# A change to a kernel

A Trainium2 kernel in raw Bass. Each change is traced through the code before it is run; then its result is given, and at the end why.

## The inputs

The reference program's inputs, by name, type and shape:

~~~text
x: float32 [6250, 256]
src: int32 [100000]
dst: int32 [100000]
edge_type_16: int32 [100000]
L0_gnn_relvectors: float32 [16, 256]
L0_gnn_w_ih: float32 [768, 256]
L0_gnn_w_hh: float32 [768, 256]
L0_gnn_b_ih: float32 [768]
L0_gnn_b_hh: float32 [768]
L0_ffn_sW1: float32 [256, 256]
L0_ffn_sb1: float32 [256]
L0_ffn_sW2: float32 [256, 128]
L0_ffn_sb2: float32 [128]
L0_ffn_sW3: float32 [128, 256]
L0_ffn_sb3: float32 [256]
L0_ffn_eW1: float32 [4, 256, 128]
L0_ffn_eb1: float32 [4, 128]
L0_ffn_eW2: float32 [4, 128, 64]
L0_ffn_eb2: float32 [4, 64]
L0_ffn_eW3: float32 [4, 64, 256]
L0_ffn_eb3: float32 [4, 256]
L0_ffn_gW: float32 [256, 4]
L0_ffn_gb: float32 [4]
L1_gnn_W: float32 [256, 256]
L1_gnn_b: float32 [256]
L1_ffn_Wr: float32 [256, 8]
L1_ffn_br: float32 [8]
L1_ffn_ln_g: float32 [8, 256]
L1_ffn_ln_b: float32 [8, 256]
L1_ffn_W1: float32 [8, 256, 1024]
L1_ffn_b1: float32 [8, 1024]
L1_ffn_W2: float32 [8, 1024, 256]
L1_ffn_b2: float32 [8, 256]
~~~

## The kernel

This version passes the check below. Parts that the changes do not touch are left out, as marked.

~~~python
from contextlib import ExitStack
import concourse.bass as bass
from concourse import mybir
F32 = mybir.dt.float32
F16 = mybir.dt.float16
FR = mybir.dt.float32r
I32 = mybir.dt.int32
ALU = mybir.AluOpType
ACT = mybir.ActivationFunctionType
AX = mybir.AxisListType.X
ds = bass.ds
P = 128
# ... lines 13 to 25 left out
CHUNKS = EP * EJ
U = 4
M = 8
MH = 8
LANDED = 4
BLOCKS = CHUNKS // U
PASS = -(-(BLOCKS + M) // M) * M
SPAN = 1024
KCOLS = (1 + PASS) * U
# ... lines 35 to 54 left out
def program(nc, a, out):
    assert NT == GROUPS * GW + 1 and EP * EJ * P >= NE and BLOCKS % LANDED == 0 and BLOCKS % 2 == 0 and M == MH and PASS % M == 0
    def narrow(value, low, high):
        return nc.s_assert_within(value, low, high, skip_runtime_bounds_check_because=LOOP)
    with ExitStack() as ctx:
        def sem(name):
            return ctx.enter_context(nc.semaphore(name))
# ... lines 62 to 64 left out
        free_after = nc.dram_tensor("free_after", (NT, PASS), I32).ap()
# ... lines 66 to 89 left out
        srcT = sb("srcT", [P, CHUNKS], I32, graph)
        windows = sb("windows", [1, 3 * NT], I32, graph)
        passes = sb("passes", [1, 1], I32, graph)
        frees = sb("frees", [1, PASS], I32, graph)
# ... lines 94 to 105 left out
        def settled(eng):
            eng.sem_inc(waits_passed, 1)
# ... lines 108 to 134 left out
        def ln_variance(dve, chain, var_ready, w, w0, stats_, mean_var_):
            settled(dve)
# ... lines 137 to 139 left out
            settled(dve)
# ... lines 141 to 163 left out
        def layer_buffers(n, where):
            return (sb(f"rows{n}", [P, M * U, (PITCH, ROW)[n]], F16, where),
                    sb(f"onehot{n}", [P, MH * U, P], F16, where), sb(f"spare{n}", [P, 1], F32, where),
# ... lines 167 to 212 left out
        upto, upto_i, base_i, free_i = (hot_words[:, k * PASS:(k + 1) * PASS] for k in range(4))
        upto_i, base_i, free_i = (v.bitcast(I32) for v in (upto_i, base_i, free_i))
        at_block = hot_words[:, 4 * PASS:6 * PASS].rearrange("p (k d) -> p k d", d=PASS)
# ... lines 216 to 256 left out
        with nc.Block() as block:
# ... lines 258 to 285 left out
            def _(pool):
# ... lines 287 to 291 left out
                nc.gpsimd.iota(upto_i[:, :], pattern=[[1, PASS]], base=0, channel_multiplier=0).then_inc(iotas, 1)
                nc.gpsimd.iota(base_i[:, :], pattern=[[1, PASS]], base=MH - M + 1, channel_multiplier=PASS).then_inc(iotas, 1)
# ... lines 294 to 373 left out
            def _(dve):
# ... lines 375 to 380 left out
                for edge in (slice(0, U), slice(U + CHUNKS, KCOLS)):
# ... lines 382 to 411 left out
                for n in range(3):
                    dst = (dstT, srcT, typeT)[n]
                    c0 = 0 if n == 1 else U
# ... lines 415 to 426 left out
                chain.link(nc.vector.tensor_single_scalar(coli[0:NT, 2:4], coli[0:NT, 0:2], U.bit_length() - 1,
# ... lines 428 to 454 left out
                chain.link(nc.vector.scalar_tensor_tensor(top, nth, float(PASS), last, ALU.mult, ALU.add))
                chain.link(nc.vector.tensor_scalar(top[:, 0:1], top[:, 0:1], 0.0, None, ALU.max))
                top = scan(top, first, ALU.max)
                chain.link(nc.vector.tensor_scalar(last, nth, float(PASS), 1.0, ALU.mult, ALU.subtract))
                chain.link(nc.vector.tensor_tensor(last, last, bump, ALU.mult))
                chain.link(nc.vector.tensor_tensor(top[:, 0:NT - 1], top[:, 0:NT - 1], last[:, 1:NT], ALU.max))
                chain.link(nc.vector.tensor_scalar(top[:, NT - 1:NT], nth[:, NT - 1:NT], float(PASS), float(BLOCKS - 1),
# ... lines 462 to 469 left out
                chain.link(nc.vector.tensor_scalar(last, nth, -float(PASS), 1.0, ALU.mult, ALU.add))
# ... lines 471 to 474 left out
                chain.link(nc.vector.scalar_tensor_tensor(bump[:, 1:NT], nth[:, 1:NT], -float(PASS), top[:, 0:NT - 1],
# ... lines 476 to 485 left out
                nc.vector.tensor_tensor(free_i[0:NT, :], bank[7][0:NT, 2 * P:2 * P + PASS], base_i[0:NT, :],
# ... lines 487 to 512 left out
                for c in range(C):
                    turned += 1
                    dve.wait_ge(raw_turned, turned)
                    nc.vector.tensor_scalar(gcnT[:, c, :], bank[(turned - 1) % 6][:, 0:D], 1.0 / SCALE, None,
                                            ALU.mult).then_inc(raw_copied, 1)
                chain.link(nc.vector.tensor_tensor(brz[:, :], bih[:, 0:4], bhh[:, 0:4], ALU.add))
                chain.end()
                variance_chain, rstd_chain = Chain(dve, "variance_chain", 1), Chain(dve, "rstd_chain", 1)
                dve.wait_ge(x_loaded, 16)
                dve.wait_ge(x_tail_loaded, 16)
                def stages(g, w, buffers):
                    stats_, mean_var_, stdev_, rstd_, h4_, part_ = buffers
                    def variance():
                        variance_chain.begin(g)
                        ln_variance(dve, variance_chain, s_var, w, g * GW, stats_, mean_var_)
                    def normalise():
                        rstd_chain.begin(g)
                        ln_rstd_(dve, rstd_chain, s_std, g, w, stdev_, rstd_)
                        nc.vector.tensor_copy(ln_mean[:, ds(g * GW, w)], mean_var_[:, 0:w, 0])
                        nc.vector.tensor_scalar(ln_rstd[:, ds(g * GW, w)], rstd_[:, 0:w], 1.0 / SCALE, None, ALU.mult)
                        dve.wait_ge(s_hi, TURN_CREDIT + 2 * g - 2)
                        ln_apply(g * GW, w, h4_, mean_var_, rstd_).then_inc(s_h, 1)
                    def first_rest():
                        dve.wait_ge(s_h, g + 1)
                        for half, lo, k in halves(w):
                            dve.wait_ge(s_hi, TURN_CREDIT + 2 * g + half + 1)
                            nc.vector.tensor_tensor(part_[:, lo:lo + k, D:2 * D], h4_[:, lo:lo + k, :],
                                                    part_[:, lo:lo + k, 0:D], ALU.subtract).then_inc(s_lo, 1)
                    return [variance, normalise, first_rest]
                table1_groups(dve, stages)
            @block.tensor
            def _(pe):
                pe.wait_ge(consts_ready, 7)
                for n in range(3):
                    pe.wait_ge(edges_float, n + 1)
                    for half in range(2):
                        j0, k = (0, 4) if half == 0 else (4, 3)
                        for j in range(k):
                            j_ = EJ - 1 - (j0 + j)
                            last = nc.tensor.matmul(bank[2 * n + half][:, j * EP:(j + 1) * EP],
                                                    edge_f[n][0:EP, j_ * P:(j_ + 1) * P], mirror[0:EP, :],
                                                    start=True, stop=True, skip_group_check=True)
                        last.then_inc(edges_turned, 1)
                pe.wait_ge(lohi_ready, 1)
                for n in range(2):
                    last = nc.tensor.transpose(bank[6][0:NT, n * EP:(n + 1) * EP], lohi[0:EP, n, :],
                                               ident[0:EP, 0:EP])
                last.then_inc(lohi_turned, 1)
                pe.wait_ge(col_ready, 1)
                for n in range(2):
                    last = nc.tensor.matmul(bank[7][0:1, n * NT:(n + 1) * NT], col[0:NT, 5 + n:6 + n], ident[0:NT, 0:NT],
                                            start=True, stop=True)
                last.then_inc(row_ready, 1)
                pe.wait_ge(col_ready, 2)
                for n, row in enumerate((3, 4)):
                    last = nc.tensor.matmul(bank[7][0:NT, 2 * NT + n:2 * NT + n + 1], tables[0:1, row, :], ones[0:1, 0:1],
                                            start=True, stop=True)
                last.then_inc(row_ready, 1)
                pe.wait_ge(col_ready, 3)
                for n in range(2):
                    last = nc.tensor.matmul(bank[7][0:NT, 2 * P:2 * P + PASS], on_pass[0:NT, n, :], at_block[0:NT, n, :],
                                            start=n == 0, stop=n == 1)
                last.then_inc(row_ready, 1)
                pe.wait_ge(loads_done, 16 * weights["loads"])
                pe.wait_ge(edges_copied, 6)
                turned = 0
                for n, blocks in enumerate((6, 6, 2)):
                    for c in range(C):
                        for j0 in range(0, blocks, 4):
                            k = min(4, blocks - j0)
                            if turned >= 6:
                                pe.wait_ge(raw_copied, turned - 5)
                            for j in range(k):
                                last = nc.tensor.transpose(bank[turned % 6][:, j * P:(j + 1) * P],
                                                           wraw[n][:, j0 + j, c * P:(c + 1) * P], ident[:, :])
                            last.then_inc(raw_turned, 1)
                            turned += 1
        setup.close()
        class Gather:
            def __init__(self, name, table, with_types):
# ... lines 593 to 598 stand in the diff
                self.hot = sem(name + "_onehot_ready")
                self.done = sem(name + "_window_done")
                self.evacuated = sem(name + "_window_evacuated")
        def window_first(eng, t):
            return eng.value_load(windows[0:1, ds(t, 1)], min_val=0, max_val=NT * PASS)
        def ring(eng, n, blocks):
            return narrow(eng.snap((n % blocks) * U), 0, (blocks - 1) * U)
        def pool_chunks(pool, q):
            count = pool.value_load(passes[0:1, 0:1], min_val=1, max_val=NT)
            with pool.Fori(0, count) as p:
# ... lines 609 to 617 stand in the diff
                    settled(pool)
# ... lines 619 to 634 stand in the diff
                with dve.If(blocks > MH):
                    dve_onehots_of(dve, q, t, MH, blocks)
            else:
                dve_onehots_of(dve, q, t, 0, dve.value_load(early[0:1, ds(t, 1)], min_val=1, max_val=MH))
        def dve_onehots_of(dve, q, t, j0, j1):
            opening = window_first(dve, t)
            before = dve.snap(opening + t)
            first = narrow(dve.value_load(windows[0:1, ds(t + 2 * NT, 1)]), 0, PASS)
            base = tbase[:, ds(t, 1)]
            if q.with_types:
                types = rows[:, :, :].rearrange("p s (c r) -> p (s c) r", r=RELS)
            def block_onehots(j):
                n = dve.snap(before + j)
                k = narrow(dve.snap((first + j) * U), 0, KCOLS - U)
                slot = ring(dve, n, MH)
                dve.wait_ge(q.used, n + 1)
                last = nc.vector.scalar_tensor_tensor(
                    onehot[:, ds(slot, U), :], iota_row[:, :].unsqueeze(1).to_broadcast([P, U, P]), base,
                    dstT[:, ds(k, U)].unsqueeze(2).to_broadcast([P, U, P]), ALU.add, ALU.is_equal)
                if q.with_types:
                    first_use = 1 if j0 > 0 or isinstance(t, int) and t == 0 else (j + (MH - 1)) // MH
                    at = dve.snap(ring(dve, dve.snap(opening + j), M) * (PITCH // RELS) + (PITCH // RELS - 1) - first_use)
                    at = narrow(at, 0, ((M - 1) * U + 1) * (PITCH // RELS) - 1)
                    last = nc.vector.tensor_tensor(
                        types[:, ds(at, U, PITCH // RELS), :],
                        iota_row[:, 0:RELS].unsqueeze(1).to_broadcast([P, U, RELS]),
                        typeT[:, ds(k, U)].unsqueeze(2).to_broadcast([P, U, RELS]), ALU.is_equal)
                last.then_inc(q.hot, 1)
            with dve.Fori(j0, j1) as j:
                block_onehots(j)
        def pe_window(pe, q, t, acc):
            first = window_first(pe, t)
            blocks = pe.value_load(windows[0:1, ds(t + NT, 1)], min_val=1, max_val=PASS + 1)
            ring_rows, hots = (ring_[:, :, :].rearrange("p s d -> p (s d)") for ring_ in (rows, onehot))
            width = D + RELS if q.with_types else D
            nc.tensor.matmul(acc[:, 0:width], zlhs, zrhs[:, 0:width], start=True, stop=False, skip_group_check=True)
            with pe.Fori(0, blocks) as j:
                m = pe.snap(first + j)
                n = pe.snap(m + t)
                slot, hot_slot = ring(pe, m, M), ring(pe, n, MH)
                row0 = narrow(pe.snap(slot * q.pitch), 0, (M - 1) * U * q.pitch)
                hot0 = narrow(pe.snap(hot_slot * P), 0, (MH - 1) * U * P)
                pe.wait_ge(q.hot, n + 1)
                pe.wait_ge(q.rows_ready, m + 1)
                for s in range(U):
                    hot = hots[:, ds(hot0 + s * P, P)]
                    for at, cols in ((0, D), (D, width)):
                        last = nc.tensor.matmul(acc[:, 0:cols], hot, ring_rows[:, ds(row0 + (s * q.pitch + at), cols)],
                                                start=False, stop=False, skip_group_check=True)
                last.then_inc(q.used, 1)
            nc.tensor.matmul(acc[:, 0:RELS], zlhs, zrhs[:, 0:RELS], start=False, stop=True,
                             skip_group_check=True).then_inc(q.done, 1)
        def pe_windows(pe, q, g, i, banks):
            t = first_window(g) + i
            only = isinstance(g, int) and g == 0
            if q.with_types and i == GW - 1:
                pe.wait_ge(q.evacuated, first_window(g) + 1)
            if not q.with_types and not (isinstance(t, int) and t < GW):
                pe.wait_ge(q.evacuated, t + 1 - GW)
            if not q.with_types and only:
                i = GW - 1
            pe_window(pe, q, t, banks[i])
        def router_buffers(name, where):
            f = {k: sb(f"{name}_{k}", [P, GW, E1], F32, where) for k in ("lg", "ex", "p", "c", "eq1", "eq2", "p2")}
            f.update({k: sb(f"{name}_{k}", [P, GW], F32, where) for k in ("m", "m1", "m2", "i", "s", "w1", "w2", "e")})
            return f
        def router_logits(f, chain, logits, bias, w, experts):
            lg = f["lg"][:, 0:w, 0:experts]
            chain.link(nc.vector.tensor_tensor(lg, logits.rearrange("p (t e) -> p t e", e=experts),
                                               bias[:, :].unsqueeze(1).to_broadcast([P, w, experts]), ALU.add))
            chain.link(nc.vector.tensor_reduce(f["m"][:, 0:w], lg, AX, ALU.max))
            m = f["m"][:, 0:w].unsqueeze(2).to_broadcast([P, w, experts])
            return nc.vector.tensor_tensor(lg, lg, m, ALU.subtract)
        def router_choice(f, chain, w, experts):
            def wide(v):
                return v[:, 0:w].unsqueeze(2).to_broadcast([P, w, experts])
            ex, p, c, eq1, eq2, p2 = (f[k][:, 0:w, 0:experts] for k in ("ex", "p", "c", "eq1", "eq2", "p2"))
            index = ts_idx[:, 0:w, 0:experts]
            chain.link(nc.vector.tensor_reduce(f["s"][:, 0:w], ex, AX, ALU.add))
            chain.link(nc.vector.reciprocal(f["s"][:, 0:w], f["s"][:, 0:w]))
# ... lines 715 to 808 left out
        def turn(g, w, b0, b1, ready, done, pe):
            pe.wait_ge(S[ready], g + 1)
# ... lines 811 to 1428 left out
        def expert_ready(eng):
            def ready(b, e, pair):
                eng.wait_ge(X["weights_ready"], e * 2 + 2)
                eng.wait_ge(X["first_small_loaded"], 16 * SMALL)
                eng.wait_ge(X["small_loaded"], e * (16 * SMALL) + CREDIT)
            return ready
# ... lines 1435 to 1440 left out
        with nc.Block() as block:
            @block.sync
            def _(sp):
                sp.sem_inc(X["small_loaded"], CREDIT)
                load_raw(sp, 1)
                with sp.Fori(0, E1 // 2) as pair:
                    for b in range(2):
                        e = pair * 2 + b
                        sp.wait_ge(X["expert_done"], e + CREDIT)
                        settled(sp)
                        def next_small():
                            sp.wait_ge(X["weights_ready"], e * 2 + 4)
                            settled(sp)
# ... lines 1454 to 1458 left out
            def _(pool):
# ... lines 1460 to 1466 left out
                def shift_to(n, at):
                    shift.begin(n + 1)
                    pool.wait_ge(X["y_ready"], n * SUB + 1)
                    settled(pool)
                    for newer, older in ((to_mid[:, :], to_old), (to_new[:, :], to_mid), (to_list[:, at], to_new)):
                        shift.link(nc.gpsimd.tensor_copy(older[:, :], newer))
                        settled(pool)
                def load(n, at):
                    pool.wait_ge(X["xs_turned"], n + CREDIT)
                    settled(pool)
                    nc.gpsimd.tensor_copy(rows_of[:, :], from_list[:, at]).then_inc(X["rows_known"], 1)
                    pool.wait_ge(X["rows_known"], n + 1)
                    settled(pool)
                    for s in range(SUB):
                        nc.gpsimd.indirect_dma_start(
                            out=xs[:, s, :], out_offset=None, in_=normal,
                            in_offset=bass.IndirectOffsetOnAxis(rows_of[:, s:s + 1], axis=0)).then_inc(X["xs_loaded"], 16)
                def store(n):
                    for s in range(SUB):
                        pool.wait_ge(X["y_ready"], n * SUB + s + 1)
                        settled(pool)
                        nc.gpsimd.indirect_dma_start(
                            out=results, out_offset=bass.IndirectOffsetOnAxis(to_old[:, s:s + 1], axis=0),
                            in_=ys[:, s, :], in_offset=None).then_inc(X["y_out"], 16)
# ... lines 1491 to 1670 left out
~~~

## The check

Each version is built for the chip and then run in the instruction-level simulator with its race detector on. The run must end, and the outputs must be finite and agree with the reference within bounds. A version can fail by a data race, a semaphore race, a deadlock, NaN or inf, wrong values, a read of memory that it has not written, or a refusal by the build. The simulator fills memory that was never written with NaN and refuses most reads of bytes that still belong to an earlier tile.

## Change 1, to the kernel above

~~~diff
--- before.py
+++ after.py
@@ -593,6 +593,7 @@
                 self.table, self.with_types = table, with_types
                 self.pitch = PITCH if with_types else ROW
                 self.landed = [sem(f"{name}_rows_landed{m}") for m in range(LANDED)]
+                self.last_landed = [sem(f"{name}_last_row_landed{m}") for m in range(2)]
                 self.rows_ready = sem(name + "_rows_ready")
                 self.frees = sem(name + "_frees")
                 self.used = sem(name + "_used")
@@ -609,9 +610,14 @@
                 pool.dma_start(frees[:, :], free_after[ds(p, 1), :]).then_inc(q.frees, 16)
                 pool.wait_ge(q.frees, p * 16 + 16)
                 settled(pool)
+                def landed_but_last(i):
+                    share = 16 * U if i % 2 == 0 else 16 * (U - 1)
+                    pool.wait_ge(q.landed[i % LANDED], p * (BLOCKS // LANDED * share) + (i // LANDED + 1) * share)
+                    settled(pool)
                 def ready(i, blocks):
-                    pool.wait_ge(q.landed[i % LANDED],
-                                 p * (BLOCKS // LANDED * 16 * U) + (i // LANDED + 1) * (16 * U))
+                    landed_but_last(i)
+                    if i % 2 == 1:
+                        pool.wait_ge(q.last_landed[i // 2 % 2], p * (BLOCKS // LANDED * 16) + (i // LANDED + 1) * 16)
                     pool.sem_inc(q.rows_ready, blocks)
                 def free(i):
                     pool.wait_ge(q.used, pool.value_load(frees[0:1, i:i + 1], min_val=1, max_val=NT * (PASS + 1) + MH))
@@ -619,16 +625,18 @@
                 free(0)
                 for i in range(BLOCKS):
                     for s in range(U):
-                        if i % 2 == 1 and s == U // 2:
+                        if i > 0 and s == (U // 2 if i % 2 == 1 else 1):
                             ready(i - 1, 1)
                         k = i * U + s
+                        landing = q.last_landed[i // 2 % 2] if i % 2 == 1 and s == U - 1 else q.landed[i % LANDED]
                         nc.gpsimd.indirect_dma_start(
                             out=rows[:, k % (M * U), 0:ROW], out_offset=None, in_=q.table,
-                            in_offset=bass.IndirectOffsetOnAxis(srcT[:, k:k + 1], axis=0)).then_inc(q.landed[i % LANDED], 16)
+                            in_offset=bass.IndirectOffsetOnAxis(srcT[:, k:k + 1], axis=0)).then_inc(landing, 16)
                     if i + 1 < BLOCKS:
                         free(i + 1)
-                    if i % 2 == 1:
-                        ready(i, 1 if i < BLOCKS - 1 else 1 + PASS - BLOCKS)
+                    if i % 2 == 1 and i + 1 < BLOCKS:
+                        landed_but_last(i)
+                ready(BLOCKS - 1, 1 + PASS - BLOCKS)
         def dve_onehots(dve, q, t, late):
             if late:
                 blocks = dve.value_load(windows[0:1, ds(t + NT, 1)], min_val=1, max_val=PASS + 1)
~~~

### Trace

1. The hunks, in order.
 - Hunk 1: `Gather` gains `last_landed`, two semaphores per object.
 - Hunk 2: a new `landed_but_last(i)`, with `share` 64 for even blocks and 48 for odd ones. `ready(i, blocks)` now calls it, and for odd `i` also waits on `q.last_landed[i // 2 % 2]`.
 - Hunk 3, first part: `ready(i - 1, 1)` now runs for every `i > 0`, at `s == 2` when `i` is odd and at `s == 1` when `i` is even. The fourth gather of an odd block increments `last_landed` in place of `landed`.
 - Hunk 3, second part: the end of an odd block calls `landed_but_last(i)` instead of `ready(i, ...)`, and one `ready(BLOCKS - 1, 1 + PASS - BLOCKS)` follows the block loop.
 - No tile, PSUM bank, shape or gather index changes.

2. Do the increments on `landed` match the waits? `LANDED` is 4, so `i % 4` has the parity of `i`, and each of the four semaphores serves blocks of one parity only.
 - `landed[0]` serves blocks 0, 4, 8..., four gathers each, 64 a block. The wait for block 0 in pass 0 is 64, for block 4 it is 128.
 - `landed[1]` serves blocks 1, 5, 9.... With `s == U - 1` diverted, three gathers add 48. The waits are 48, 96, 144.
 - Per pass each semaphore gets `BLOCKS // LANDED` blocks. The assertion `BLOCKS % LANDED == 0` makes this exact, so the base `p * (BLOCKS // LANDED * share)` is the sum of all former passes. The counts agree.

3. Does `last_landed` agree too? Odd blocks 1, 3, 5, 7 give `i // 2 % 2` = 0, 1, 0, 1. Block 1 waits for (0+1)*16 = 16 on index 0. Block 5 waits for (1+1)*16 = 32 on index 0. Block 3 waits for 16 and block 7 for 32, both on index 1. Each index gets one increment of 16 per four blocks, hence `BLOCKS // LANDED * 16` per pass, which is the base used. The landing expression and the wait use the same index.

4. Can a wait be met by a different set of increments? The Trainium skill's DMA page warns that two DMAs in flight on one semaphore can fill each other's count, so an intermediate value does not say which bytes landed.
 - `landed_but_last(1)` asks for 48 on `landed[1]`, when gathers 4, 5 and 6 are the only increments ever issued to it. Gather 7 is outstanding but increments `last_landed[0]`, so it cannot supply a part of the 48. Full arrival is needed.
 - The next user of `landed[1]` is block 5, issued after `ready(1, 1)` at block 2, `s == 1`.
 - The next user of `last_landed[0]` is gather 23 of block 5, also after `ready(1, 1)` has waited for 16.
 - For even blocks, block 0 is waited in full at block 1, `s == 2`, before block 4 increments `landed[0]`.
 - The separate semaphore is what makes the partial wait sound.

5. And across passes? The last odd block `BLOCKS - 1` skips the inner call because `i + 1 < BLOCKS` is false. `ready(BLOCKS - 1, ...)` then waits for both its 48 and its 16. It is indented inside `with pool.Fori(0, count) as p:`, so it runs each pass. Block `BLOCKS - 2` is even and was waited at `s == 2` of the last block; block `BLOCKS - 3` was waited at `s == 1` of block `BLOCKS - 2`. Every gather of pass `p` has landed before pass `p + 1` begins.

6. Is the total on `rows_ready` kept? `ready(0..BLOCKS-2, 1)` gives `BLOCKS - 1` increments of 1, then the final one adds `1 + PASS - BLOCKS`. The sum is `PASS`. The order is still block order: block 1 at `i=2`, block 2 at `i=3`, block 3 at `i=4`. The tensor side waits `pe.wait_ge(q.rows_ready, m + 1)`, so count `m + 1` still means block `m` has landed.

7. Does any path publish an odd block with its last gather pending? The bare `landed_but_last(i)` contains only a wait and `settled(pool)`; `pool.sem_inc(q.rows_ready, blocks)` stands after the `if i % 2 == 1` wait. The fourth slot cannot be read early. The increment sits on Pool's sequencer after Pool's own wait on that DMA's full semaphore, and no Pool compute result is being announced by it.

8. Deadlock: does a `free` now wait on a block not yet published?
 - Before, at odd `i`, `free(i + 1)` ran with blocks through `i - 1` published, since `ready(i)` came after it. Now the same: `ready(i - 1)` ran at `s == 2`.
 - At even `i`, `free(i + 1)` formerly ran with `i - 1` published at the end of the previous block. Now `i - 1` is published at `s == 1`, still ahead of `free(i + 1)` at the end of block `i`. For `i = 0` nothing was published either way.
 - Publication of an odd block slips only behind one gather issue. That gather, the first of block `i + 1`, has its slot released by `free(i + 1)` already. The lines forming `free_after` are partly left out, but each call's threshold and the published prefix are the same as before. No new edge closes a cycle.

9. Slot overlap: can gather 8 (block 2, `s = 0`) hit a slot in flight while gather 7 is pending? The slots are `k % 32`: 8 against 7. With M = 8, block 8 reuses block 0's slots only after `free(8)`. The old writes to those slots landed and were published through block 6 by then. No overlap arises.

10. Descriptors outstanding: formerly at most four gathers of an even block plus two of the next, six. Now one leftover plus one, published down to one, then three more give four, then two give six. The peak is still six, so ring pressure does not grow.

11. Neighbours on Pool: the bare wait is followed by `settled(pool)`, then a gather. In `ready` the first wait is followed by `settled(pool)`, the second by `sem_inc`. No two waits become adjacent. The repeated `landed[i % LANDED]` wait is already satisfied and harmless. The gather's operands are unchanged and legal for Pool; `srcT` is the same source.

12. Semaphore budget: two more per `Gather`, against the 256 on the core, of which some are reserved. The number of objects and other semaphores is left out, so the total cannot be formed; the growth is small. Whether omitted code resets `landed` by list is not printed either.

13. Weighing: no printed line yields a fault. The riskiest access is the tensor engine's read of slot 3 of an odd block, filled by the gather on `last_landed`. It is closed by `pool.wait_ge(q.last_landed[i // 2 % 2], ...)` ahead of `pool.sem_inc(q.rows_ready, blocks)`, with the one-in-flight argument of step 4. The remaining risk is the unseen semaphore total. The forecast is that the version passes.

Verdict before the run: it passes the check (chance of passing: 88 in 100).

### Result

The version passed the check. It also gave the right result on a Trainium2 chip.

## Why change 1 passed

A near version failed with a semaphore race:

~~~text
SemaphoreRace: Pool (I-805) waits for semaphore $130 g1_rows_landed1 >= 48, which can be met by Pool (I-775) (incremented it to 16), Pool (I-778) (incremented it to 32), Pool (I-787) (incremented it to 48) and also by Pool (I-778) (incremented it to 32), Pool (I-787) (incremented it to 48), Pool (I-790) (incremented it to 64): on hardware the wait may pass after either.
~~~

From that version to this one:

~~~diff
--- before.py
+++ after.py
@@ -594,4 +594,5 @@
                 self.pitch = PITCH if with_types else ROW
                 self.landed = [sem(f"{name}_rows_landed{m}") for m in range(LANDED)]
+                self.last_landed = [sem(f"{name}_last_row_landed{m}") for m in range(2)]
                 self.rows_ready = sem(name + "_rows_ready")
                 self.frees = sem(name + "_frees")
@@ -610,14 +611,15 @@
                 pool.wait_ge(q.frees, p * 16 + 16)
                 settled(pool)
+                def landed_but_last(i):
+                    share = 16 * U if i % 2 == 0 else 16 * (U - 1)
+                    pool.wait_ge(q.landed[i % LANDED], p * (BLOCKS // LANDED * share) + (i // LANDED + 1) * share)
+                    settled(pool)
                 def ready(i, blocks):
-                    pool.wait_ge(q.landed[i % LANDED],
-                                 p * (BLOCKS // LANDED * 16 * U) + (i // LANDED + 1) * (16 * U))
+                    landed_but_last(i)
+                    if i % 2 == 1:
+                        pool.wait_ge(q.last_landed[i // 2 % 2], p * (BLOCKS // LANDED * 16) + (i // LANDED + 1) * 16)
                     pool.sem_inc(q.rows_ready, blocks)
                 def free(i):
                     pool.wait_ge(q.used, pool.value_load(frees[0:1, i:i + 1], min_val=1, max_val=NT * (PASS + 1) + MH))
-                    settled(pool)
-                def paced(i):
-                    pool.wait_ge(q.landed[i % LANDED],
-                                 p * (BLOCKS // LANDED * 16 * U) + i // LANDED * (16 * U) + 16 * (U - 1))
                     settled(pool)
                 free(0)
@@ -627,11 +629,12 @@
                             ready(i - 1, 1)
                         k = i * U + s
+                        landing = q.last_landed[i // 2 % 2] if i % 2 == 1 and s == U - 1 else q.landed[i % LANDED]
                         nc.gpsimd.indirect_dma_start(
                             out=rows[:, k % (M * U), 0:ROW], out_offset=None, in_=q.table,
-                            in_offset=bass.IndirectOffsetOnAxis(srcT[:, k:k + 1], axis=0)).then_inc(q.landed[i % LANDED], 16)
+                            in_offset=bass.IndirectOffsetOnAxis(srcT[:, k:k + 1], axis=0)).then_inc(landing, 16)
                     if i + 1 < BLOCKS:
                         free(i + 1)
                     if i % 2 == 1 and i + 1 < BLOCKS:
-                        paced(i)
+                        landed_but_last(i)
                 ready(BLOCKS - 1, 1 + PASS - BLOCKS)
         def dve_onehots(dve, q, t, late):
~~~

The weak place is the early wait on three of an odd block's four gathers. For block 1 in pass 0, `landed_but_last(1)` waits for 48 on `landed[1]`. Only gathers 4, 5 and 6 have incremented it, because `landing = q.last_landed[i // 2 % 2] if i % 2 == 1 and s == U - 1 else q.landed[i % LANDED]` sends gather 7 elsewhere. All three must be complete. `ready` then requires 16 on `last_landed[0]` before `pool.sem_inc(q.rows_ready, blocks)`. Block 5, the next user of both semaphores, is issued after that.

The near version's `paced(1)` waits for `16 * (U - 1)`, also 48, while all four gathers increment `landed[1]`. Its message names that semaphore and two of the possible sets: I-775, I-778, I-787, or I-778, I-787, I-790. The counts 16, 32, 48 and 64 are the first four increments of that semaphore, so the four ids are block 1's gathers. The near version already published through `ready(i - 1, 1)` and the final `ready(BLOCKS - 1, 1 + PASS - BLOCKS)`, each after a full count of 64, so what differs, besides a `settled(pool)` inside `ready`, is the separate semaphore and the shares of 48 and 16.

The rule comes from the Trainium skill's DMA page, that an intermediate value does not say which bytes landed; the message agrees. This version also ran correctly on a chip; no chip run of the near version is shown.

The trace in hindsight. The forecast was right. Step 4 decided it: it names the partial count as the hazard and shows that gather 7 "cannot supply a part of the 48". The near version fails at exactly that wait. Steps 2, 3, 5 and 6 recount correctly: 64 and 48 a block, 16 per four blocks, and (`BLOCKS` - 1) + (1 + `PASS` - `BLOCKS`) = `PASS`. Step 10's peak of six gathers also recounts. Step 12 rested on left-out lines for the semaphore total; the build accepting the version settles that doubt. Step 8 relied on `free_after`, partly left out, but argued only from unchanged thresholds and the published prefix, which the printed code supports.

To carry over. When a wait is moved to a partial count of several DMAs in flight on one semaphore, check that every increment the wait does not count is ordered after the wait or after the increments it counts; giving the outstanding one its own semaphore, and waiting on it before publishing, keeps the count unambiguous.
